# A change to a kernel

A Trainium2 kernel in raw Bass. Each change is traced through the code before it is run; then its result is given, and at the end why.

## The inputs

From the reference program:

~~~python
kernel_name = 'mk_prb_d1_jaxref_r4_a3a1dd'
~~~

The reference program's inputs, by name, type and shape:

~~~text
L0_attn_x: float32 [2, 2048, 256]
L0_attn_Wqk_t: float32 [256, 256]
L0_attn_Wv_t: float32 [256, 256]
L0_attn_Wo_t: float32 [256, 256]
L0_attn_tau_t: float32 [16, 1, 1]
L0_attn_Wqk_c: float32 [256, 256]
L0_attn_Wv_c: float32 [256, 256]
L0_attn_Wo_c: float32 [256, 256]
L0_attn_tau_c: float32 [8, 1, 1]
L0_attn_ln1_w: float32 [256]
L0_attn_ln1_b: float32 [256]
L0_attn_ln2_w: float32 [256]
L0_attn_ln2_b: float32 [256]
L0_attn_gamma1: float32 [256]
L0_attn_gamma2: float32 [256]
L0_ffn_router_W: float32 [256, 8]
L0_ffn_router_b: float32 [8]
L0_ffn_W1: float32 [8, 256, 1024]
L0_ffn_b1: float32 [8, 1024]
L0_ffn_W2: float32 [8, 1024, 256]
L0_ffn_b2: float32 [8, 256]
~~~

## The kernel

This version passes the check below. Parts that the changes do not touch are left out, as marked.

~~~python
from contextlib import ExitStack
import numpy as np
import concourse.bass as bass
from concourse import mybir
F32 = mybir.dt.float32
F32R = mybir.dt.float32r
I32 = mybir.dt.int32
U32 = mybir.dt.uint32
ALU = mybir.AluOpType
ACT = mybir.ActivationFunctionType
AX = mybir.AxisListType
P = 128
EPS = 1e-5
def at_least(eng, sem, value):
    if isinstance(value, int) and value <= 0:
        return
    eng.wait_ge(sem, value)
def apart(eng):
    eng.nop(nofuse=True)
def build(nc, x, Wqk_t, Wv_t, Wo_t, tau_t, Wqk_c, Wv_c, Wo_c, tau_c, ln1_w, ln1_b, ln2_w, ln2_b,
          gamma1, gamma2, router_W, router_b, W1, b1, W2, b2, out):
    NB, S, D = x.shape
    H = tau_t.shape[0]
    CH = tau_c.shape[0]
    DH = D // H
    CD = D // CH
    NE, _, F = W1.shape
    KC = D // P
    FC = F // P
    TOK = NB * S
    TILES = TOK // P
    TB = S // P
    GT = 4
    GROUPS = TILES // GT
    GN = GT * P
    GB = GROUPS // NB
    HC = P // DH
    SLOT_TILES = (TOK - NE) // P + NE
    VW = DH + 1
    NCHUNK = S // 512
    QK_SCALE = 1.0 / float(np.sqrt(DH))
    CQ_SCALE = 1.0 / float(np.sqrt(S))
    xt = x.rearrange("b (t p) d -> p (b t) d", p=P)
    outt = out.rearrange("b (t p) d -> p (b t) d", p=P)
    q_parts = nc.dram_tensor("q_parts", [2, NB * D, S], F32).ap()
    w_parts = nc.dram_tensor("w_parts", [2, NB * H, S], F32).ap()
    x_slots = nc.dram_tensor("x_slots", [SLOT_TILES * P, D], F32).ap()
    y_slots = nc.dram_tensor("y_slots", [SLOT_TILES * P, D], F32).ap()
    xn_rows = nc.dram_tensor("xn_rows", [P, TILES, D], F32).ap()
    b1_cols = nc.dram_tensor("b1_cols", [NE, P, FC], F32).ap()
    with ExitStack() as ctx:
        def sb(name, shape, dt=F32):
            return ctx.enter_context(nc.sbuf_tensor(name, shape, dt))
        def sem(name):
            return ctx.enter_context(nc.semaphore(name))
        ps = ctx.enter_context(nc.psum_tensor("ps", [P, 8, 512], F32))
# ... lines 57 to 68 stand in the diff
        wqkc = sb("wqkc", [P, KC, D])
        woc = sb("woc", [P, KC, D])
        wvcT = sb("wvcT", [P, KC, D])
        l1w = sb("l1w", [P, KC])
        l1b = sb("l1b", [P, KC])
        l2w = sb("l2w", [P, D])
        l2b = sb("l2b", [P, D])
        g1r = sb("g1r", [P, D])
        g2r = sb("g2r", [P, D])
        tau_e = sb("tau_e", [P, NB * H])
        tauc = sb("tauc", [P, KC])
        ones = sb("ones", [P, P])
        blockones = sb("blockones", [P, P])
        diag = sb("diag", [P, CD])
        gate = sb("gate", [P, TILES])
        pos_u = sb("pos_u", [P, TILES], U32)
        emap = sb("emap", [1, SLOT_TILES], I32)
        nhalf = sb("nhalf", [P, GT])
        mv1 = sb("mv1", [P, 2, GT, 2])
        mv2 = sb("mv2", [P, 2, GT, 2])
        st1 = sb("st1", [P, 2, GT, 6])
        ve1 = sb("ve1", [P, 2, GT])
        ve2 = sb("ve2", [P, 2, GT])
        rs1 = sb("rs1", [P, 2, GT])
        rs2 = sb("rs2", [P, 2, GT])
        xg = sb("xg", [P, 2, GT, D])
        mid = ctx.enter_context(ExitStack())
        stat = mid.enter_context(nc.sbuf_tensor("stat", [P, 2, S], F32R))
        mov = mid.enter_context(nc.sbuf_tensor("mov", [P, 2, S // 2], F32R))
        work = mid.enter_context(nc.sbuf_tensor("work", [P, 9952], F32))
        def views(area):
            at = [0]
            def take(shape, dt=F32):
                n = int(np.prod(shape))
                words = n if dt == F32 else n // 2
                v = area[:, at[0]:at[0] + words]
                at[0] += words
                assert at[0] <= area.shape[1], at[0]
                if dt != F32:
                    v = v.bitcast(dt)
                if len(shape) > 1:
                    names = "abcdef"[:len(shape)]
                    v = v.rearrange("p (" + " ".join(names) + ") -> p " + " ".join(names),
# ... lines 112 to 118 stand in the diff
        aT = take([2, KC, GN])
        qp = views(XN_REST)([2, 2, KC, GN])
        take = views(early[:, :])
        wqk = take([KC, D])
        wv = take([KC, D])
        wvc = take([KC, D])
        take = views(early[:, :])
        xs = take([3, D])
        b2s = take([3, D])
        take = views(work[:, :])
        Vh = take([2, TB, VW])
        lent = take([2 * 2 * GN])
        wp = views(lent)([2, 2, GN])
        take_b = views(lent)
        osb = take_b([2, 512])
        hT = take_b([FC, P])
# ... lines 135 to 141 stand in the diff
        qr = take_b([KC, GN])
        wf = take_b([GN])
        wr = take_b([GN])
        spare = take([3 * GN])
        take_b = views(spare)
        lg = take_b([TILES, NE])
        ex = take_b([TILES, NE])
        mask = take_b([TILES, NE])
        cnt = take_b([TILES, NE])
        cum = take_b([TILES, NE])
# ... lines 152 to 156 left out
        s32 = take([4, TILES])
# ... lines 158 to 166 left out
        b1T = take([NE * FC])
# ... lines 168 to 187 left out
        xn_kept = [sem("xn_kept0"), sem("xn_kept1")]
# ... lines 189 to 196 left out
        v_taken = sem("v_taken")
# ... lines 198 to 215 left out
        v_copied = sem("v_copied")
        tau_bits = tau_e[:, :].bitcast(I32)
        HALF = P // 2
        AUX = 3 * DH
# ... lines 220 to 224 left out
        def fill_stack(sp, i, hh):
            r0 = i * 2 * DH + hh * DH
            w = w_parts[:, bass.ds(i * 2 + hh, 1), :].rearrange("c h n -> (c h) n")
            for r in range(2):
                at = r * HALF
                for k, part in enumerate((0, 0, 1)):
                    sp.dma_start(stat_raw[at + k * DH:at + (k + 1) * DH, hh], q_parts[part, bass.ds(r0, DH), :]
                                 ).then_inc(stack_loaded[hh], 16)
                for k, part in enumerate((0, 1, 0)):
                    sp.dma_start(mov_raw[at + k * DH:at + (k + 1) * DH, hh].rearrange("d (k n) -> d k n", k=2),
                                 q_parts[part, bass.ds(r0, DH), :].rearrange("d (k r n) -> d r k n", r=2, k=2)[:, r]
                                 ).then_inc(stack_loaded[hh], 16)
                sp.dma_start(stat_raw[at + AUX + 2:at + AUX + 4, hh], w).then_inc(stack_loaded[hh], 16)
# ... lines 238 to 245 stand in the diff
            @block.sync
            def _(sp):
                def load_x(G, par):
                    at_least(sp, xn_ready, G - 1)
                    sp.dma_start(xg[:, par], xt[:, bass.ds(G * GT, GT), :]).then_inc(xload[par], 16)
                def keep(G, par):
                    sp.wait_ge(xn_ready, G + 1)
                    sp.dma_start(XN[:, bass.ds(G * GT, GT), :], xng[:, par]).then_inc(xn_kept[par], 16)
                    sp.dma_start(xn_rows[:, bass.ds(G * GT, GT), :], xng[:, par]).then_inc(xn_kept[par], 16)
                def store_q(G, par):
                    b, tok = G // GB, (G % GB) * GN
                    sp.wait_ge(q_split, G + 1)
                    for part in range(2):
                        sp.dma_start(q_parts[part, bass.ds(b * D, D), bass.ds(tok, GN)]
                                     .rearrange("(c p) n -> p c n", p=P), qp[:, par, part]).then_inc(q_stored[par], 16)
                def store_w(G, par):
                    b, tok = G // GB, (G % GB) * GN
                    sp.wait_ge(w_split, G + 1)
                    for c in range(KC):
                        sp.dma_start(w_parts[:, bass.ds(b * H + c * HC, HC), bass.ds(tok, GN)].rearrange("c h n -> h c n"),
# ... lines 266 to 277 left out
                for b in range(NB):
                    const(tau_e[:, b * H:(b + 1) * H], tau_t.rearrange("h a b -> (h a b)").partition_broadcast(P))
# ... lines 280 to 285 left out
                sp.dma_start(b1row[0:NE * FC], b1.rearrange("e (c p) -> (e c) p", p=P)).then_inc(turned_loaded, 16)
# ... lines 287 to 311 left out
            def _(pool):
                nc.gpsimd.memset(nhalf[:, :], -0.5)
                nc.gpsimd.memset(zero, 0.0).then_inc(zero_made, 1)
                nc.gpsimd.memset(ident[:, :], 0.0)
                nc.gpsimd.memset(ones[:, :], 1.0)
                nc.gpsimd.memset(tri, 1.0)
# ... lines 318 to 324 stand in the diff
                                        base=0, pattern=[[-1, P]], channel_multiplier=1)
                nc.gpsimd.affine_select(out=tri, in_=tri, compare_op=ALU.is_gt, fill=0.0,
                                        base=0, pattern=[[1, P]], channel_multiplier=-1)
                nc.gpsimd.affine_select(out=sel[:, 0:HC], in_=sel[:, 0:HC], compare_op=ALU.is_ge, fill=0.0,
                                        base=0, pattern=[[-DH, HC]], channel_multiplier=1)
# ... lines 330 to 334 left out
                nc.gpsimd.affine_select(out=sel[:, 0:HC], in_=sel[:, 0:HC], compare_op=ALU.is_ge, fill=0.0,
                                        base=DH - 1, pattern=[[DH, HC]], channel_multiplier=-1)
# ... lines 337 to 350 left out
                def back(G, par):
# ... lines 352 to 357 left out
                    at_least(pool, w_stored[par], 2 * 16 * (G // 2))
# ... lines 359 to 366 left out
                def group(G, par, last=False):
# ... lines 368 to 370 left out
                    if not isinstance(G, int) or G >= 2:
# ... lines 372 to 385 left out
                pool.wait_ge(v_taken, 2 * GB)
# ... lines 387 to 392 left out
            def _(dve):
                def stats_x(G, par):
# ... lines 395 to 407 left out
                    nc.vector.tensor_scalar(ve1[:, par], mv1[:, par, :, 1], EPS, None, ALU.add).then_inc(var1_ready, 1)
                def make_xn(G, par):
# ... lines 410 to 429 left out
                    nc.vector.tensor_scalar(ve2[:, par], mv2[:, par, :, 1], EPS, None, ALU.add).then_inc(var2_ready, 1)
# ... lines 431 to 463 left out
                nc.vector.tensor_tensor(lg, ps[:, 2, 0:TILES * NE].rearrange("p (t e) -> p t e", e=NE),
                                        rb.unsqueeze(1).broadcast_to([P, TILES, NE]), ALU.add).then_inc(lg_ready, 1)
# ... lines 466 to 478 left out
            def _(act):
                def take_turned(G, par, k):
                    act.wait_ge(tr_ready, 4 * G + k + 1)
                    if k == 0:
                        at_least(act, router_done, G - 1)
                    if k == 2:
                        at_least(act, v_ready, 2 * (G - 1))
                    if k < 2:
                        nc.scalar.copy(xnT[:, par, k], ps[:, k]).then_inc(tr_taken, 1)
# ... lines 488 to 490 left out
                def take_q(G, par):
                    for M in range(KC):
                        act.wait_ge(q_ready, 2 * G + M + 1)
                        if M == 0:
                            at_least(act, q_split, G)
                            at_least(act, w_ready, G)
                        nc.scalar.activation(sq[:, M], ps[:, 3 + M], ACT.Square)
                        nc.scalar.copy(qf[:, M], ps[:, 3 + M]).then_inc(q_taken, 1)
# ... lines 499 to 507 stand in the diff
                    nc.scalar.copy(wf[0:64], ps[0:64, 7]).then_inc(w_taken, 1)
                def group(G, par, last=False):
                    take_q(G, par)
                    if not last:
# ... lines 512 to 531 left out
                nc.scalar.copy(b1T, ps[:, 0, 0:NE * FC]).then_inc(b1_copied, 1)
                nc.scalar.copy(wvcT[:, :, :], ps[:, 1].rearrange("p (a b) -> p a b", a=KC))
            @block.tensor
            def _(pe):
                def turn(G, par, k):
# ... lines 537 to 541 left out
                    at_least(pe, tr_taken, 4 * G + k - 1)
                    for t in range(GT):
                        last = nc.tensor.transpose(ps[:, k % 2, t * P:(t + 1) * P],
                                                   src[:, par, t, (k % 2) * P:(k % 2 + 1) * P], ident[:, :])
                    last.then_inc(tr_ready, 1)
                def router(G, par):
                    pe.wait_ge(tr_taken, 4 * G + 2)
                    for t in range(GT):
                        for c in range(KC):
                            last = nc.tensor.matmul(ps[:, 2, bass.ds((G * GT + t) * NE, NE)],
# ... lines 552 to 554 left out
                def product_q(G, par):
                    pe.wait_ge(tr_taken, 4 * G + 4)
                    for M in range(KC):
                        at_least(pe, q_taken, 2 * (G - 1) + M + 1)
# ... lines 559 to 570 left out
                def product_w(G):
                    pe.wait_ge(q_taken, 2 * G + 2)
                    at_least(pe, w_taken, G)
# ... lines 574 to 603 left out
                nc.tensor.transpose(ps[:, 0, 0:NE * FC], b1row[0:NE * FC], ident[0:NE * FC, 0:NE * FC])
                for d in range(KC):
                    for k in range(KC):
                        last = nc.tensor.transpose(ps[:, 1, (d * KC + k) * P:(d * KC + k + 1) * P],
                                                   wvc[:, k, d * P:(d + 1) * P], ident[:, :])
                last.then_inc(b1_turned, 1)
        take_w = views(XNW[:, :])
        w1s = take_w([3, KC, F])
        w2s = take_w([3, FC, D])
        b1s = take([3, FC])
        take_s = views(spare)
        xsT = take_s([3, KC, P])
        ysb = take_s([3, D])
        PAIRS = NB * H // 2
# ... lines 618 to 624 stand in the diff
        logits_ready = sem("logits_ready")
        probs_ready = sem("probs_ready")
        av_done = sem("av_done")
        o_cleared = sem("o_cleared")
        o_copied = sem("o_copied")
        rec_ready = sem("rec_ready")
        ring_ready = sem("ring_ready")
        ring_taken = sem("ring_taken")
        y_ready = sem("y_ready")
        y_taken = sem("y_taken")
        y_stored = [sem(f"y_stored{k}") for k in range(3)]
        scattered = sem("scattered")
        def ring_base(i, experts):
            if isinstance(i, int) and i == 0:
                return 0
# ... lines 640 to 667 stand in the diff
            return RING + (first + k) % 2
        x_again = [sem("x_again0"), sem("x_again1")]
        xn_back = sem("xn_back")
        with nc.Block() as block:
            @block.sync
            def _(sp):
                def load_stack(i, hh):
                    at_least(sp, logits_ready, 2 * (STEPS * (i - 1) + TB * (hh + 1)))
                    fill_stack(sp, i, hh)
                def load_tile(i, tt):
                    n = 3 * (i - FIRST) + tt
                    at_least(sp, y_taken, n - 2)
                    e = sp.value_load(emap[0:1, bass.ds(n, 1)], min_val=0, max_val=NE - 1)
                    def get(dst, src):
                        sp.dma_start(dst, src).then_inc(tile_loaded[tt], 16)
                    get(xs[:, tt], x_slots[bass.ds(n * P, P), :])
                    get(w1s[:, tt], W1[bass.ds(e, 1)].rearrange("e (c p) f -> p (e c) f", p=P))
                    get(b1s[:, tt], b1_cols[bass.ds(e, 1)].rearrange("e p c -> (e p) c"))
                    get(w2s[:, tt], W2[bass.ds(e, 1)].rearrange("e (c p) n -> p (e c) n", p=P))
                    get(b2s[:, tt], b2[bass.ds(e, 1), :].broadcast_to([P, D]))
# ... lines 688 to 702 left out
                for i in range(FIRST - 1):
# ... lines 704 to 707 left out
                sp.wait_ge(scattered, 16 * TILES)
                for tt in range(3):
                    load_tile(FIRST, tt)
                load_stack(FIRST, 0)
                load_stack(FIRST, 1)
# ... lines 713 to 722 left out
                for tt, groups in ((0, (0, 1, 6, 7)), (1, (2, 3)), (2, (4, 5))):
                    sp.wait_ge(y_taken, 3 * (PAIRS - 1 - FIRST) + tt + 1)
                    for G in groups:
                        at = slice(G * GT, (G + 1) * GT)
                        sp.dma_start(XN[:, at], xn_rows[:, at]).then_inc(xn_back, 16)
            @block.gpsimd
            def _(pool):
                def copy_v(i, hh):
                    at_least(pool, av_done, STEPS * (i - 1) + TB * (hh + 1))
                    apart(pool)
                    fill_v(i, hh)
                def store_y(i, tt):
                    n = 3 * (i - FIRST) + tt
                    pool.wait_ge(y_taken, n + 1)
                    pool.dma_start(y_slots[bass.ds(n * P, P), :], ysb[:, tt]).then_inc(y_stored[tt], 16)
                pool.wait_ge(routed, 1)
                pool.wait_ge(slots_zeroed, 16)
                for par in range(2):
                    pool.wait_ge(xn_kept[par], 32 * GROUPS // 2)
                for t in range(TILES):
                    if t == TILES // 2:
                        copy_v(1, 0)
                    nc.gpsimd.indirect_dma_start(x_slots, bass.IndirectOffsetOnAxis(ap=pos_u[:, t:t + 1], axis=0),
                                                 XN[:, t], None).then_inc(scattered, 16)
                copy_v(1, 1)
                for i in range(2, FIRST + 1):
                    copy_v(i, 0)
                    copy_v(i, 1)
                with pool.Fori(FIRST, PAIRS - 1) as i:
# ... lines 752 to 756 left out
                for tt in range(3):
                    store_y(PAIRS - 1, tt)
                for tt in range(3):
                    pool.wait_ge(y_stored[tt], 16 * (PAIRS - FIRST))
            @block.scalar
            def _(act):
                head_scale = act.alloc_register("head_scale")
                def body(i, route=False):
                    for s in range(STEPS):
                        g = STEPS * i + s
                        if route and s == 2:
                            act.wait_ge(logits_shifted, 1)
                            nc.scalar.activation(ex, lg, ACT.Exp).then_inc(logits_exp, 1)
                        if s % TB == 0:
                            act.reg_load(head_scale, tau_bits[0:1, bass.ds(2 * i + s // TB, 1)])
# ... lines 772 to 783 stand in the diff
            @block.vector
            def _(dve):
                nc.vector.memset(ps[:, AV], 0.0).then_inc(o_cleared, 1)
                def take_o(i, hh):
                    head = 2 * i + hh
                    dve.wait_ge(av_done, TB * (head + 1))
                    nc.vector.tensor_copy(osb[:, hh], ps[:, AV]).then_inc(o_copied, 1)
                def norm(i, experts, use, hh, shift):
                    head = 2 * (i + shift) + hh
                    k = use[("o", hh, shift)]
                    t4 = ps[:, bank(i, k)].rearrange("p (k j c) -> p j k c", k=4, j=NCHUNK)
                    dve.wait_ge(ring_ready, ring_base(i, experts) + k + 1)
                    r = rec[:, hh].rearrange("p (j k) -> p j k", j=NCHUNK)
# ... lines 797 to 831 stand in the diff
                    ins.then_inc(dve_route_step, 1)
                    dve.wait_ge(dve_route_step, n[0])
                def over_experts(v):
                    return v.unsqueeze(2).broadcast_to([P, TILES, NE])
                def over_tiles(v):
                    return v.unsqueeze(1).broadcast_to([P, TILES, NE])
# ... lines 838 to 842 left out
                mark(nc.vector.tensor_reduce(sm, ex, AX.X, ALU.add))
# ... lines 844 to 849 left out
                mark(nc.vector.tensor_scalar(s8[:, 0], io_e, float(NE), None, ALU.add))
                mark(nc.vector.scalar_tensor_tensor(lg, lg, -float(NE), over_tiles(s8[:, 0]), ALU.mult, ALU.add))
# ... lines 852 to 854 left out
                mark(nc.vector.tensor_copy(cnt, ps[:, Y, TILES * NE:2 * TILES * NE].rearrange("p (t e) -> p t e", e=NE)))
                for e in range(NE):
                    last = nc.vector.tensor_tensor_scan(cum[:, :, e], ones[:, 0:TILES], cnt[:, :, e], 0.0,
                                                        ALU.mult, ALU.add)
                mark(last)
                mark(nc.vector.tensor_scalar(s8[:, 1], cum[:, TILES - 1], float(P - 1), None, ALU.add))
# ... lines 861 to 863 left out
                mark(nc.vector.tensor_tensor_scan(s8[:, 3], ones[:, 0:NE], s8[:, 2], 0.0, ALU.mult, ALU.add))
# ... lines 865 to 867 left out
                mark(nc.vector.tensor_tensor(cum, cum, over_tiles(s8[:, 5]), ALU.add))
                mark(nc.vector.tensor_tensor(cum, ps[:, Y, 0:TILES * NE].rearrange("p (t e) -> p t e", e=NE), cum, ALU.add))
                mark(nc.vector.tensor_tensor(cum, cum, mask, ALU.mult))
                mark(nc.vector.tensor_reduce(mx, cum, AX.X, ALU.add))
# ... lines 872 to 874 left out
                mark(nc.vector.tensor_reduce(ek1[0:1], ek[0:1], AX.X, ALU.add))
                mark(nc.vector.tensor_scalar(ek1[0:1], ek1[0:1], float(NE - 1), None, ALU.min))
                mark(nc.vector.tensor_copy(emap[:, :], ek1[0:1]))
                nc.vector.tensor_copy(pos_u[:, :], mx).then_inc(routed, 1)
                dve.wait_ge(late_loaded, 16 * N_LATE)
                mark(nc.vector.tensor_tensor(wo[:, :, :], wo[:, :, :],
# ... lines 881 to 892 stand in the diff
            def _(pe):
                def logits(i, s):
                    hh, m = s // TB, s % TB
                    g = STEPS * i + s
                    if m == 0:
                        pe.wait_ge(stack_loaded[hh], 16 * STACK_DMAS * (i + 1))
                    for half in range(2):
                        at_least(pe, probs_ready, 2 * g + half - 1)
                        for r in range(2):
                            rows = slice(r * HALF, r * HALF + ROWS)
                            last = nc.tensor.matmul(ps[:, 2 * half + r], stat[rows, hh, m * P:(m + 1) * P],
                                                    mov[rows, hh, half * 512:(half + 1) * 512], start=True, stop=True,
                                                    tile_position=(r * HALF, 0))
                        last.then_inc(logits_ready, 1)
                def values(i, s):
                    hh, m = s // TB, s % TB
                    g = STEPS * i + s
                    if m == 0:
                        pe.wait_ge(v_copied, 2 * i + hh + 1)
                        at_least(pe, o_copied, 2 * i + hh)
# ... lines 913 to 919 stand in the diff
                    pe.wait_ge(o_copied, 2 * (i + shift) + hh + 1)
                    for c in range(4):
# ... lines 922 to 934 stand in the diff
                            picks, n = mask.rearrange("p t e -> p (t e)"), TILES * NE
# ... lines 936 to 979 stand in the diff
        late = sb("late", [P, 15616])
        take = views(late[:, :])
        AT = take([2, KC, GN])
        a2g = take([2, GT, D])
        a2T = take([KC, TOK])
        a2s = take([2, KC, GN])
        take_m = views(XN_REST)
        gram = take_m([NB, KC, D])
        t1 = take_m([NB, KC, D])
        rr = take_m([NB, KC, D])
        mb = take_m([NB, KC, D])
        pblk = take([NB, KC, P])
        dd = take([NB, KC, CD])
        dm = take([NB, KC, CD])
        ll = take([NB, KC, CD])
        c4 = take([NB, 3, KC])
# ... lines 996 to 1035 left out
        with nc.Block() as block:
            @block.sync
            def _(sp):
                def load(G, par):
                    sp.wait_ge(x_added, G - 1)
                    sp.dma_start(xg[:, par], xt[:, bass.ds(G * GT, GT), :]).then_inc(x_again[par], 16)
                def store(G):
                    sp.wait_ge(fin_taken, 2 * G + 2)
                    sp.dma_start(outt[:, bass.ds(G * GT, GT), :], XN[:, bass.ds(G * GT, GT)]).then_inc(out_stored, 16)
# ... lines 1045 to 1051 left out
            def _(pool):
# ... lines 1053 to 1055 left out
                def add_x(G, par):
# ... lines 1057 to 1059 left out
                    nc.gpsimd.tensor_tensor(xv, xv, xg[:, par], ALU.add).then_inc(x_added, 1)
# ... lines 1061 to 1071 left out
            def _(act):
                def take_at(G, par):
                    for c in range(KC):
# ... lines 1075 to 1077 left out
                        nc.scalar.copy(AT[:, par, c], ps[:, c]).then_inc(ring3_taken, 1)
                def take_a2(G, par):
                    for c in range(KC):
                        act.wait_ge(ring3_ready, use_a2(G) + c + 1)
                        nc.scalar.copy(a2T[:, c, bass.ds(G * GN, GN)], ps[:, c]).then_inc(ring3_taken, 1)
# ... lines 1083 to 1085 left out
                def take_gram(b):
                    act.wait_ge(gram_done, GB * (b + 1))
                    bank = ps[:, 4 + b].rearrange("p (c n) -> p c n", c=KC)
                    nc.scalar.copy(gram[:, b], bank).then_inc(gram_copied, 1)
                    act.wait_ge(corner_turned, b + 1)
                    nc.scalar.copy(gram[:, b, 1, 0:P], bank[:, 1, 0:P]).then_inc(gram_copied, 1)
                def take_t(b):
                    act.wait_ge(t_ready, b + 1)
                    nc.scalar.copy(t1[:, b].rearrange("p c n -> p (c n)"), ps[:, T_BANK[b]]).then_inc(t_copied, 1)
# ... lines 1095 to 1097 left out
                def take_r(b):
                    act.wait_ge(r_ready, b + 1)
                    nc.scalar.copy(rr[:, b].rearrange("p c n -> p (c n)"), ps[:, R_BANK[b]]).then_inc(r_copied, 1)
                def stage_f(G, par):
                    at_least(act, fin_ready, 2 * (G - 1))
                    nc.scalar.copy(a2s[:, par], a2T[:, :, bass.ds(G * GN, GN)]).then_inc(staged, 1)
# ... lines 1104 to 1128 left out
            def _(dve):
# ... lines 1130 to 1141 left out
                def make_x1(G, par):
                    for k in range(2):
                        dve.wait_ge(wo_ready, 2 * G + k + 1)
                        xv = XN[:, bass.ds(G * GT + 2 * k, 2)]
                        nc.vector.tensor_tensor(xv, ps[:, 2 + k].rearrange("p (t d) -> p t d", t=2), xv,
                                                ALU.add).then_inc(x1_ready, 1)
# ... lines 1148 to 1156 left out
                    nc.vector.tensor_scalar(ve1[:, par], mv1[:, par, :, 1], EPS, None, ALU.add).then_inc(var3_ready, 1)
# ... lines 1158 to 1172 left out
                def mark(ins):
                    n[0] += 1
                    ins.then_inc(alg_step, 1)
# ... lines 1176 to 1214 left out
                def final(G, par):
                    add_expert(G, par)
                    for k in range(2):
                        dve.wait_ge(fin_ready, 2 * G + k + 1)
                        xv = XN[:, bass.ds(G * GT + 2 * k, 2)]
                        nc.vector.tensor_tensor(xv, ps[:, FIN[par] + k].rearrange("p (t d) -> p t d", t=2), xv,
                                                ALU.add).then_inc(fin_taken, 1)
# ... lines 1222 to 1237 left out
                dve.wait_ge(gathered, 16 * TILES)
# ... lines 1239 to 1248 left out
                        final(2 * it + par, par)
            @block.tensor
            def _(pe):
                def turn_a(G):
                    b, t0 = G // GB, (G % GB) * GT
# ... lines 1254 to 1260 stand in the diff
                    pe.wait_ge(ring3_taken, use_a(G) + 2)
                    for k in range(2):
                        at_least(pe, x1_ready, 2 * (G - 1) + k + 1)
                        for t in range(2):
                            for c in range(KC):
# ... lines 1266 to 1269 left out
                def turn_a2(G, par):
                    pe.wait_ge(a2_ready, G + 1)
                    for c in range(KC):
                        pe.wait_ge(ring3_taken, use_a2(G) + c - 1)
                        for t in range(GT):
                            last = nc.tensor.transpose(ps[:, c, t * P:(t + 1) * P], a2g[:, par, t, c * P:(c + 1) * P],
                                                       ident[:, :])
                        last.then_inc(ring3_ready, 1)
                def gram_of(G, par):
                    pe.wait_ge(a2_ready, G + 1)
                    bank = ps[:, 4 + G // GB]
                    for t in range(GT):
                        nc.tensor.matmul(bank[:, 0:D], a2g[:, par, t, 0:P], a2g[:, par, t],
                                         start=False, stop=False, skip_group_check=True)
                        last = nc.tensor.matmul(bank[:, D + P:2 * D], a2g[:, par, t, P:D], a2g[:, par, t, P:D],
                                                start=False, stop=False, skip_group_check=True)
                    last.then_inc(gram_done, 1)
                def corner(b):
                    pe.wait_ge(gram_copied, 2 * b + 1)
                    nc.tensor.transpose(ps[:, 4 + b, D:D + P], gram[:, b, 0, P:D], ident[:, :]).then_inc(corner_turned, 1)
# ... lines 1290 to 1296 left out
                def product_dots(b):
                    pe.wait_ge(t_copied, b + 1)
                    at_least(pe, alg_shifted, b)
# ... lines 1300 to 1399 left out
~~~

## The check

Each version is built for the chip and then run in the instruction-level simulator with its race detector on. The run must end, and the outputs must be finite and agree with the reference within bounds. A version can fail by a data race, a semaphore race, a deadlock, NaN or inf, wrong values, a read of memory that it has not written, or a refusal by the build. The simulator fills memory that was never written with NaN and refuses most reads of bytes that still belong to an earlier tile.

## Change 1, to the kernel above

~~~diff
--- before.py
+++ after.py
@@ -57,12 +57,11 @@
         XNW = sb("XNW", [P, 3 * 2 * KC * F])
         XN = XNW[:, 0:TILES * D].rearrange("p (t d) -> p t d", t=TILES)
         XN_REST = XNW[:, TILES * D:]
-        Aflat = sb("A", [P, NB * H * TB * DH])
-        A_heads = Aflat[:, :].rearrange("p (b t h d) -> p b t h d", b=NB, t=TB, h=H)
-        A_rows = Aflat[:, :].rearrange("p (b t n) -> p b t n", b=NB, t=TB)
-        Vflat = sb("V", [P, NB * H * TB * VW])
-        V = Vflat[:, :].rearrange("p (h m d) -> p h m d", h=NB * H, m=TB)
-        YG = Vflat[:, 0:TILES * D].rearrange("p (t d) -> p t d", t=TILES)
+        shared = sb("shared", [P, TILES * D])
+        Vflat = sb("V", [P, NB * TB * D])
+        V = Vflat[:, :].rearrange("p (b m h d) -> p b m h d", b=NB, m=TB, h=H)
+        A_rows = Vflat[:, :].rearrange("p (b t n) -> p b t n", b=NB, t=TB)
+        YG = shared[:, :].rearrange("p (t d) -> p t d", t=TILES)
         ident = sb("ident", [P, P])
         early = sb("early", [P, 3 * KC * D])
         wo = sb("wo", [P, KC, D])
@@ -112,7 +111,9 @@
                                     **{k: s for k, s in zip(names, shape)})
                 return v
             return take
-        take = views(Aflat[:, :])
+        DEEP = 4
+        probs = views(shared[:, :])([DEEP, S])
+        take = views(shared[:, :])
         xng = take([2, GT, D])
         zg = take([2, GT, D])
         xnT = take([2, KC, GN])
@@ -135,7 +136,6 @@
         rec = take([2, TB])
         scale = take([2])
         big = take([2 * S])
-        probs = big.rearrange("p (a b) -> p a b", a=2)
         take_b = views(big)
         qf = take_b([KC, GN])
         sq = take_b([KC, GN])
@@ -238,8 +238,9 @@
                 sp.dma_start(mov_raw[at + AUX:at + AUX + 2, hh].rearrange("d (k n) -> d k n", k=2),
                              w.rearrange("d (k r n) -> d r k n", r=2, k=2)[:, r]).then_inc(stack_loaded[hh], 16)
         def fill_v(i, hh):
-            nc.gpsimd.tensor_copy(Vh[:, hh], V[:, bass.ds(2 * i + hh, 1)].rearrange("p h m d -> p (h m) d")
-                                  ).then_inc(v_copied, 1)
+            head = 2 * i + hh
+            nc.gpsimd.tensor_copy(Vh[:, hh, :, 0:DH], V[:, bass.ds(head // H, 1), :, bass.ds(head % H, 1)]
+                                  .rearrange("p b m h d -> p (b h m) d")).then_inc(v_copied, 1)
         N_CONST = 8 + NB
         N_LATE = 7 + CH
         with nc.Block() as block:
@@ -318,7 +319,7 @@
                 nc.gpsimd.memset(sel[:, 0:HC], -0.5)
                 nc.gpsimd.memset(sel[:, HC:], 0.0)
                 nc.gpsimd.memset(blockones[:, :], 1.0)
-                nc.gpsimd.memset(V[:, :, :, DH:VW], 1.0)
+                nc.gpsimd.memset(Vh[:, :, :, DH:VW], 1.0)
                 nc.gpsimd.iota(io_i[0:1], pattern=[[1, SLOT_TILES]], base=0, channel_multiplier=0).then_inc(pool_step, 1)
                 pool.wait_ge(pool_step, 1)
                 nc.gpsimd.affine_select(out=ident[:, :], in_=ident[:, :], compare_op=ALU.not_equal, fill=1.0,
@@ -499,9 +500,8 @@
                 def take_v(G, k):
                     b, m0 = G // GB, (G % GB) * GT
                     act.wait_ge(v_ready, 2 * G + k + 1)
-                    nc.scalar.copy(
-                        V[:, bass.ds(b * H, H), bass.ds(m0 + 2 * k, 2), 0:DH].rearrange("p h m d -> p m h d"),
-                        ps[:, 5 + k].rearrange("p (m h d) -> p m h d", m=2, h=H)).then_inc(v_taken, 1)
+                    nc.scalar.copy(A_rows[:, bass.ds(b, 1), bass.ds(m0 + 2 * k, 2)].rearrange("p b m n -> p (b m n)"),
+                                   ps[:, 5 + k]).then_inc(v_taken, 1)
                 def take_w(G, par):
                     act.wait_ge(w_ready, G + 1)
                     at_least(act, w_split, G)
@@ -618,7 +618,7 @@
         STEPS = 2 * TB
         FIRST = PAIRS - SLOT_TILES // 3
         assert SLOT_TILES == 3 * (PAIRS - FIRST)
-        SUBS = 10
+        ROUNDS = STEPS // 2
         TILE_DMAS = 5
         AV, Y, RING = 4, 5, 6
         tile_loaded = [sem(f"tile_loaded{k}") for k in range(3)]
@@ -640,28 +640,30 @@
             if not experts:
                 return 2 * i - 1
             return 2 * FIRST - 1 + 32 * (i - FIRST)
-        def plan(i, experts):
-            steps = []
-            for s in range(STEPS):
-                uses = []
-                if experts and s < 3 * SUBS:
-                    sub = s % SUBS
-                    if sub == 0:
-                        uses += [("x", s // SUBS, 0), ("x", s // SUBS, 1)]
-                    elif sub <= FC:
-                        uses += [("h", s // SUBS, sub - 1)]
-                if s == 1 and not (isinstance(i, int) and i == 0):
-                    uses += [("o", 1, -1)]
-                if s == TB + 1:
-                    uses += [("o", 0, 0)]
-                steps.append(uses)
+        def plain_plan(i):
+            steps = [[] for _ in range(STEPS)]
+            if not (isinstance(i, int) and i == 0):
+                steps[1].append(("o", 1, -1))
+            steps[TB + 1].append(("o", 0, 0))
             return steps
+        def expert_plan():
+            rounds = [[] for _ in range(ROUNDS)]
+            for tt in range(3):
+                at = 5 * tt
+                rounds[at] += [("x", tt, 0), ("x", tt, 1)]
+                for r in range(4):
+                    rounds[at + 1 + r] += [("h", tt, 2 * r), ("h", tt, 2 * r + 1)]
+                    rounds[at + 2 + r] += [("y", tt, 2 * r), ("y", tt, 2 * r + 1)]
+            rounds[0].append(("o", 1, -1))
+            rounds[ROUNDS // 2].append(("o", 0, 0))
+            return [sorted(r, key=lambda u: "xhyo".index(u[0])) for r in rounds]
         def use_numbers(uses_by_step):
             table, k = {}, 0
             for uses in uses_by_step:
                 for u in uses:
-                    table[u] = k
-                    k += 1
+                    if u[0] != "y":
+                        table[u] = k
+                        k += 1
             return table
         def bank(i, k):
             first = 0 if isinstance(i, int) and i == 0 else 1
@@ -772,12 +774,14 @@
                         for half in range(2):
                             act.wait_ge(logits_ready, 2 * g + half + 1)
                             if half == 0:
-                                at_least(act, av_done, g - 1)
-                            nc.scalar.activation(probs[:, s % 2, half * 1024:(half + 1) * 1024],
+                                at_least(act, av_done, g - DEEP + 1)
+                            nc.scalar.activation(probs[:, s % DEEP, half * 1024:(half + 1) * 1024],
                                                  ps[:, 2 * half:2 * half + 2].rearrange("p a b -> p (a b)"),
                                                  ACT.Exp, scale=head_scale
                                                  ).then_inc(probs_ready, 1)
                 act.wait_ge(scales_made, 1)
+                for par in range(2):
+                    act.wait_ge(xn_kept[par], 32 * GROUPS // 2)
                 body(0, route=True)
                 with act.Fori(1, PAIRS) as i:
                     body(i)
@@ -797,35 +801,46 @@
                     nc.vector.reciprocal(r, t4[:, :, :, DH]).then_inc(rec_ready, 1)
                     dve.wait_ge(rec_ready, head + 1)
                     nc.vector.tensor_tensor(
-                        A_heads[:, bass.ds(head // H, 1), :, bass.ds(head % H, 1)]
+                        V[:, bass.ds(head // H, 1), :, bass.ds(head % H, 1)]
                         .rearrange("p b (j k) h d -> p (b h j) k d", j=NCHUNK),
                         t4[:, :, :, 0:DH], r.unsqueeze(3).broadcast_to([P, NCHUNK, 4, DH]), ALU.mult
                     ).then_inc(ring_taken, 1)
-                def body(i, experts):
-                    uses = plan(i, experts)
+                def plain_body(i):
+                    uses = plain_plan(i)
                     use = use_numbers(uses)
                     for s in range(STEPS):
                         if s == 0 and not (isinstance(i, int) and i == 0):
                             take_o(i - 1, 1)
                         if s == TB:
                             take_o(i, 0)
-                        for u in uses[s]:
+                        for kind, a, b in uses[s]:
+                            norm(i, False, use, a, b)
+                def expert_body(i):
+                    rounds = expert_plan()
+                    use = use_numbers(rounds)
+                    for n in range(ROUNDS):
+                        if n == 0:
+                            take_o(i - 1, 1)
+                        if n == ROUNDS // 2:
+                            take_o(i, 0)
+                        for u in rounds[n]:
                             kind, a, b = u
-                            k = use[u]
                             if kind == "o":
-                                norm(i, experts, use, a, b)
-                                continue
-                            dve.wait_ge(ring_ready, ring_base(i, experts) + k + 1)
-                            if kind == "x":
-                                nc.vector.tensor_copy(xsT[:, a, b], ps[:, bank(i, k), 0:P]).then_inc(ring_taken, 1)
+                                norm(i, True, use, a, b)
+                            elif kind == "y":
+                                if b == FC - 1:
+                                    dve.wait_ge(y_ready, 3 * (i - FIRST) + a + 1)
+                                    at_least(dve, y_stored[a], 16 * (i - FIRST))
+                                    nc.vector.tensor_tensor(ysb[:, a], ps[:, Y, 0:D], b2s[:, a], ALU.add
+                                                            ).then_inc(y_taken, 1)
                             else:
-                                nc.vector.tensor_scalar(hT[:, b], ps[:, bank(i, k), 0:P], b1s[:, a, b:b + 1], 0.0,
-                                                        ALU.add, ALU.max).then_inc(ring_taken, 1)
-                        if experts and s < 3 * SUBS and s % SUBS == SUBS - 1:
-                            tt = s // SUBS
-                            dve.wait_ge(y_ready, 3 * (i - FIRST) + tt + 1)
-                            at_least(dve, y_stored[tt], 16 * (i - FIRST))
-                            nc.vector.tensor_tensor(ysb[:, tt], ps[:, Y, 0:D], b2s[:, tt], ALU.add).then_inc(y_taken, 1)
+                                k = use[u]
+                                dve.wait_ge(ring_ready, ring_base(i, True) + k + 1)
+                                if kind == "x":
+                                    nc.vector.tensor_copy(xsT[:, a, b], ps[:, bank(i, k), 0:P]).then_inc(ring_taken, 1)
+                                else:
+                                    nc.vector.tensor_scalar(hT[:, b], ps[:, bank(i, k), 0:P], b1s[:, a, b:b + 1], 0.0,
+                                                            ALU.add, ALU.max).then_inc(ring_taken, 1)
                 n = [0]
                 def mark(ins):
                     n[0] += 1
@@ -881,12 +896,12 @@
                                              g1r[:, :].unsqueeze(1).broadcast_to([P, KC, D]), ALU.mult))
                 mark(nc.vector.tensor_scalar(tauc[:, :], tauc[:, :], CQ_SCALE, None, ALU.mult))
                 mark(nc.vector.tensor_reduce(diag[:, :], ident[:, :].rearrange("p (a b) -> p b a", b=CD), AX.X, ALU.add))
-                body(0, False)
+                plain_body(0)
                 with dve.Fori(1, FIRST) as i:
-                    body(i, False)
-                body(FIRST, True)
+                    plain_body(i)
+                expert_body(FIRST)
                 with dve.Fori(FIRST + 1, PAIRS) as i:
-                    body(i, True)
+                    expert_body(i)
                 take_o(PAIRS - 1, 1)
                 norm(PAIRS, True, {("o", 1, -1): 0}, 1, -1)
             @block.tensor
@@ -913,7 +928,7 @@
                     pe.wait_ge(probs_ready, 2 * g + 2)
                     for j in range(NCHUNK):
                         last = nc.tensor.matmul(ps[32 * j:32 * j + VW, AV], Vh[:, hh, m],
-                                                probs[:, s % 2, j * 512:(j + 1) * 512],
+                                                probs[:, s % DEEP, j * 512:(j + 1) * 512],
                                                 start=(m == 0), stop=(m == TB - 1), tile_position=(0, 32 * j))
                     last.then_inc(av_done, 1)
                 def turn_o(i, k, hh, shift):
@@ -922,13 +937,13 @@
                         last = nc.tensor.transpose(ps[:, bank(i, k), c * P:(c + 1) * P],
                                                    osb[:, hh, c * P:(c + 1) * P], ident[:, :])
                     last.then_inc(ring_ready, 1)
-                def body(i, experts, last_one=False, route=False):
-                    uses = plan(i, experts)
+                def plain_body(i, route=False):
+                    uses = plain_plan(i)
                     use = use_numbers(uses)
                     for s in range(STEPS):
                         if s + 1 < STEPS:
                             logits(i, s + 1)
-                        elif not last_one:
+                        else:
                             logits(i + 1, 0)
                         if route and s == 10:
                             pe.wait_ge(mask_ready, 1)
@@ -936,44 +951,59 @@
                             nc.tensor.matmul(ps[:, Y, 0:n], tri, picks, start=True, stop=True)
                             nc.tensor.matmul(ps[:, Y, n:2 * n], ones[:, :], picks, start=True, stop=True
                                              ).then_inc(ranks_ready, 1)
-                        sub, tt = s % SUBS, s // SUBS
                         for u in uses[s]:
-                            kind, a, b = u
-                            k = use[u]
-                            at_least(pe, ring_taken, ring_base(i, experts) + k - 1)
-                            if kind == "o":
-                                turn_o(i, k, a, b)
-                            elif kind == "x":
-                                if b == 0:
-                                    pe.wait_ge(tile_loaded[a], 16 * TILE_DMAS * (i - FIRST + 1))
-                                nc.tensor.transpose(ps[:, bank(i, k), 0:P], xs[:, a, b * P:(b + 1) * P],
-                                                    ident[:, :]).then_inc(ring_ready, 1)
-                            else:
-                                if b == 0:
-                                    pe.wait_ge(ring_taken, ring_base(i, experts) + use[("x", a, 1)] + 1)
-                                for c in range(KC):
-                                    last = nc.tensor.matmul(ps[:, bank(i, k), 0:P], w1s[:, a, c, b * P:(b + 1) * P],
-                                                            xsT[:, a, c], start=(c == 0), stop=(c == KC - 1))
-                                last.then_inc(ring_ready, 1)
-                        if experts and tt < 3 and sub >= 2:
-                            c = sub - 2
-                            pe.wait_ge(ring_taken, ring_base(i, experts) + use[("h", tt, c)] + 1)
-                            if c == 0:
-                                at_least(pe, y_taken, 3 * (i - FIRST) + tt)
-                            ins = nc.tensor.matmul(ps[:, Y, 0:D], hT[:, c], w2s[:, tt, c],
-                                                   start=(c == 0), stop=(c == FC - 1))
-                            if c == FC - 1:
-                                ins.then_inc(y_ready, 1)
+                            at_least(pe, ring_taken, ring_base(i, False) + use[u] - 1)
+                            turn_o(i, use[u], u[1], u[2])
                         values(i, s)
+                def expert(i, u, use):
+                    kind, a, b = u
+                    if kind == "y":
+                        pe.wait_ge(ring_taken, ring_base(i, True) + use[("h", a, b)] + 1)
+                        if b == 0:
+                            at_least(pe, y_taken, 3 * (i - FIRST) + a)
+                        ins = nc.tensor.matmul(ps[:, Y, 0:D], hT[:, b], w2s[:, a, b],
+                                               start=(b == 0), stop=(b == FC - 1))
+                        if b == FC - 1:
+                            ins.then_inc(y_ready, 1)
+                        return
+                    k = use[u]
+                    at_least(pe, ring_taken, ring_base(i, True) + k - 1)
+                    if kind == "o":
+                        turn_o(i, k, a, b)
+                    elif kind == "x":
+                        if b == 0:
+                            pe.wait_ge(tile_loaded[a], 16 * TILE_DMAS * (i - FIRST + 1))
+                        nc.tensor.transpose(ps[:, bank(i, k), 0:P], xs[:, a, b * P:(b + 1) * P],
+                                            ident[:, :]).then_inc(ring_ready, 1)
+                    else:
+                        if b == 0:
+                            pe.wait_ge(ring_taken, ring_base(i, True) + use[("x", a, 1)] + 1)
+                        for c in range(KC):
+                            last = nc.tensor.matmul(ps[:, bank(i, k), 0:P], w1s[:, a, c, b * P:(b + 1) * P],
+                                                    xsT[:, a, c], start=(c == 0), stop=(c == KC - 1))
+                        last.then_inc(ring_ready, 1)
+                def expert_body(i, last_one=False):
+                    rounds = expert_plan()
+                    use = use_numbers(rounds)
+                    for n in range(ROUNDS):
+                        logits(i, 2 * n + 1)
+                        for u in rounds[n]:
+                            expert(i, u, use)
+                        if n + 1 < ROUNDS:
+                            logits(i, 2 * n + 2)
+                        elif not last_one:
+                            logits(i + 1, 0)
+                        values(i, 2 * n)
+                        values(i, 2 * n + 1)
                 logits(0, 0)
                 pe.wait_ge(o_cleared, 1)
-                body(0, False, route=True)
+                plain_body(0, route=True)
                 with pe.Fori(1, FIRST) as i:
-                    body(i, False)
-                body(FIRST, True)
+                    plain_body(i)
+                expert_body(FIRST)
                 with pe.Fori(FIRST + 1, PAIRS - 1) as i:
-                    body(i, True)
-                body(PAIRS - 1, True, True)
+                    expert_body(i)
+                expert_body(PAIRS - 1, True)
                 at_least(pe, ring_taken, ring_base(PAIRS, True) - 1)
                 turn_o(PAIRS, 0, 1, -1)
         mid.close()
@@ -1254,7 +1284,8 @@
                     for c in range(KC):
                         at_least(pe, ring3_taken, use_a(G) + c - 1)
                         for t in range(GT):
-                            last = nc.tensor.transpose(ps[:, c, t * P:(t + 1) * P], A_rows[:, b, t0 + t, c * P:(c + 1) * P],
+                            last = nc.tensor.transpose(ps[:, c, t * P:(t + 1) * P],
+                                                       A_rows[:, b, t0 + t, c * P:(c + 1) * P],
                                                        ident[:, :])
                         last.then_inc(ring3_ready, 1)
                 def project(G, par):
~~~

### Trace

1. Hunks, in order.
- Buffers: `Aflat` goes; new `shared` [P, TILES*D]; `V` is laid out (b m h d) without the ones column; `A_rows` is a view of `Vflat`; `YG` moves to `shared`.
- `DEEP = 4`; `probs` [4, S] over `shared`; `xng`, `zg`, `xnT`, `aT` move to `shared`.
- The old `probs` view of `big` goes.
- `fill_v` copies only columns 0:DH of `Vh`.
- The ones memset moves from `V` to `Vh[:, :, :, DH:VW]`.
- `take_v` writes `A_rows` flat.
- `SUBS` becomes `ROUNDS`; new `plain_plan`, `expert_plan`; "y" uses take no ring number.
- ACT: `probs` ring of 4, `av_done` threshold changed, new `xn_kept` waits.
- DVE: `norm` writes into `V`; bodies split.
- PE: `values` indexes `s % DEEP`; bodies split, new order; `turn_a` only reformatted.

2. Sizes. The tail list names groups 0..7, so GROUPS=8, TILES=32, TOK=4096. Four column tiles in `values` give NCHUNK=4, S=2048, NB=2, TB=16, STEPS=32, ROUNDS=16. `KC` = 2 (banks `3 + M`, one bank viewed as KC×D), D=256. The old plan has SUBS=10 with h at subs 1..FC and y at subs 2..9, so FC=8, NE=8 from `s8`. SLOT_TILES = 4088//128 + 8 = 39, PAIRS−FIRST = 13. `tau_t` is [16, 1, 1], so H=16, DH=16, PAIRS=16, FIRST=3, VW=17; `AUX + 4 = 3*DH + 4` fits HALF=64.

3. Space. `shared` is 32×256 = 8192 words. `probs` takes 4×2048 = 8192. `xng`, `zg`, `xnT`, `aT` take 2048 each, 8192 total; both `take` asserts hold exactly. Old `Aflat` was 8192, old `V` 8704, new `V` 8192: the total shrinks by 512 words.

4. Layouts. `ps[:, 5 + k]` holds (m h d) with m=2, 512 words; `A_rows[b, m0+2k : +2]` is 2×256 contiguous words in (m, h d) order, equal to V's (b m h d). `fill_v` source merges (b h m) with b, h of size 1, giving [P, 16, 16], matching `Vh[:, hh, :, 0:DH]`. `norm` writes `V[b, :, h]` as (j k)=t, d, the same addresses `A_heads` had relative to `A_rows`. Shapes agree. `head // H` and `head % H` on a loop register already appear in `norm`.

5. Ones column. `Vh` is the first take of `work`, 544 words, with no printed alias in `work`; it is memset once on Pool in block 1 and `fill_v` never touches column DH. Do two Pool writes clash? The memset covers column 16, the first `fill_v` columns 0:16, disjoint bytes. PE reads it in block 2 after `v_copied`, which a later Pool instruction increments.

6. `norm` now overwrites V in place: has `fill_v` read that head first? Head h: `fill_v` incs `v_copied` to h+1; `values` waits `v_copied >= 2i+hh+1`, incs `av_done`; `take_o` waits `av_done >= TB*(head+1)`; `turn_o` waits `o_copied`; `norm` waits `ring_ready`. The read is complete before the write. Other heads' `fill_v` reads (heads h+1, h+2, ...) sit at different h columns, interleaved at 16-word runs but disjoint. The first `fill_v` calls near line 385 wait `v_taken >= 2*GB`, covering batch 0, which holds heads 0 and 1; later heads are copied in block 2.

7. `probs` overlays `xng`. The last DMA readers of `xng` are the two `keep` DMAs. Per parity: 4 groups × 2 DMAs × 16 = 128; the wait is `32 * 8 // 2` = 128 on each semaphore, the full count. ACT waits on both before `body(0)`. `zg`, `xnT`, `aT` are read by engines in block 1 only; `XN` for the scatter lives in `XNW`, untouched. The old `probs` region (`qf`, `sq`, `wf`) is simply left free.

8. `YG` in `shared`. The gather lines are left out; `gathered` is waited on in block 3. If the gathers are in block 3, the last `probs` readers are block-2 matmuls. Pool's printed block-2 tail ends with the `y_stored` waits and issues no gather. `A_rows` in V no longer shares bytes with `YG`, so `turn_a` reads are free of the gathers.

9. `probs` ring. Step g writes slot g%4 (STEPS=32 is a multiple of 4); the previous reader is `values(g-4)`, which brings `av_done` to g−3 = g−DEEP+1. g=0..3: no wait; g=4: `av_done >= 1`; g=511: 508. Correct.

10. Ring numbering. Per expert pair: 3×(2 x + 8 h) + 2 o = 32, equal to the constant in `ring_base`. Round contents: 0: x00, x01, o(1,−1); 1: h00, h01; 2: h02, h03, y00, y01; 4: h06, h07, y04, y05; 5: x10, x11, y06, y07; 6: h10, h11; 8: h14, h15, y12, y13, o(0,0); 15: y26, y27 (at=10, r=3: index 15, in range). PE and DVE build the same table and order. Bank reuse: use k waits `ring_taken >= base+k−1`, use k−2 released; parity holds since bases are odd.

11. `hT` overwrite: h10 in round 6 writes `hT[:, 0]` after PE's `ring_ready` from a matmul issued after y00..y07; the Trainium skill, TensorE page, states matmuls complete in program order. `hT[:, 6]` for tile 1 comes in round 9, after y06 in round 5. Bank Y: y10 (round 7) waits `y_taken >= 3(i−FIRST)+1`, given by DVE in round 5. One accumulation group at a time lives in Y. `xsT[:, a]` is rewritten a pair later behind `ring_ready`.

12. Deadlock on PE↔ACT. Round n: `logits(2n+1)` waits `probs_ready >= 2g+half−1`, ACT step 2n, needing `av_done >= 2n−3`, met. `logits(2n+2)` needs ACT step 2n+1, needing `av_done >= 2n−2` locally; 2n values are done. `values(2n+1)` needs ACT step 2n+1, done. No cycle.

13. PE↔DVE. Round 0: DVE `take_o(i−1,1)` needs `av_done >= 32i`, given in the previous round 15; PE's `turn_o` then passes `o_copied >= 2i`. Round 8: `take_o(i,0)` needs 32i+16, given in round 7; `values(i,16)` waits `o_copied >= 2i+1`. Round 5: DVE takes x10, x11, then waits `y_ready`, which PE gives after `ring_taken` for h07 from round 4. x10 waits `tile_loaded[1]`, whose `load_tile` needs `y_taken >= n−2`, tile 1 of the previous pair, finished in its round 10.

14. SP and Pool queues. `logits(i,16)` is issued in round 7, needing stack 1 of pair i, which waits on logits of pair i−1. `logits(i+1,0)` in round 15 needs `load_stack(i+1,0)`, waiting on `logits(i,15)`, round 7. The loop orders at lines 713–722 and 752–756 are left out. y completions fall after 10, 20, 30 values, against steps 9, 19, 29 before, so their positions relative to `av_done` 16 and 32 are unchanged: y0 < 16 < y1 < y2 < 32. The tail `take_o(15,1)`, `turn_o(16,...)`, `norm` use base 5+416=421, unchanged.

15. Weighing. No fault certain on any schedule was found. The riskiest new accesses are ACT's first `probs` write over `xng`, closed by `act.wait_ge(xn_kept[par], 128)`, and `norm`'s in-place write to V, closed by the `v_copied` chain. Residual risk lies in the omitted queue orders, the gather into `YG`, and the build's handling of the new register-indexed access patterns. The forecast is a pass.

Verdict before the run: it passes the check (chance of passing: 72 in 100).

### Result

The version passed the check. It also gave the right result on a Trainium2 chip.

## Why change 1 passed

A near version failed with a data race:

~~~text
RaceCondition: Single-core race (core 0)
WRITE(shared) without proper synchronization with prior op READ(shared) that updates xn_kept1 to 128, but this WRITE only waited on xn_kept1 >= 96. The prior op is SDMA packets on HWDGE queue of SP (qSPDynamicHW) engines 0,1,2,3,4,5,6,7,8,9,10,11,12,13,14,15 (#73 on engine 0).
Prior Instruction I-218 :  SP DMACopy out=[dt.float32@xn_rows_set+7168:[[8192, 128], [1, 1024]]] in=[dt.float32@shared_set+1024:[[8192, 128], [1, 1024]]] queue=qSPDynamicHW mode=Copy oob_is_err=True cce_op=AluOpType.bypass single_packet=False ant_dge_precooked=True  update:S[xn_kept1]+=16
[cut]
~~~

From that version to this one:

~~~diff
--- before.py
+++ after.py
@@ -781,4 +781,6 @@
                                                  ).then_inc(probs_ready, 1)
                 act.wait_ge(scales_made, 1)
+                for par in range(2):
+                    act.wait_ge(xn_kept[par], 32 * GROUPS // 2)
                 body(0, route=True)
                 with act.Fori(1, PAIRS) as i:
~~~

The exposed place is `probs = views(shared[:, :])([DEEP, S])`, which lies over `xng`. In the earlier kernel `probs` was a view of `big`, so ACT's Exp writes did not touch the bytes that `keep` reads.

The message names that reader: an SP DMA to `xn_rows_set+7168` (group 7 × 1024 words) from `shared_set+1024`, which is `xng[:, 1]`. Words 1024 to 2047 are also the second half of `probs` slot 0. The racing write is cut from the message; it is likely that `ACT.Exp` activation in `body(0, route=True)`.

Each parity has 4 groups × 2 DMAs × 16 = 128 increments. The near version's writer was ordered only after `xn_kept1 >= 96`, which is groups 1, 3 and 5, through lines left out. So the end of the first block did not cover group 7's DMAs for the checker.

The rule comes from the Trainium skill, "DMA: Bandwidth & Descriptors": the ordering a kernel has for a DMA is its completion semaphore at the full count. The message agrees. `act.wait_ge(xn_kept[par], 32 * GROUPS // 2)` waits for 128 on both parities, the total of all increments, so no partial count can meet it. On a chip, the near version could store probabilities into `xn_rows`; not run.

The trace in hindsight. No step's conclusion was found false. One wording in step 8 was: `A_rows` "no longer" sharing bytes with `YG` is wrong, since in the earlier kernel `A_rows` lay in `Aflat` and `YG` in `Vflat`, so they did not share bytes before either. Step 7 decided it: it named the `keep` DMAs as readers of `xng` and counted 128, the value in the message. The step 8192 and the count 1024 in the message agree with TILES × D and GT × D from the sizes of step 2; NE=8 came from the name `s8` and DH=16 from the shape of `tau_t`. Resting on left-out lines: step 6 (the first `fill_v` calls), step 7 (readers of `zg`, `xnT`, `aT`), step 8 (the gather into `YG`), step 14 (SP and Pool loop orders). The pass settles, for this run, the gather, those queue orders and the build of the register-indexed patterns; the chip run gave the right result separately.

To carry over. When a change moves a buffer onto SBUF bytes that an earlier phase's DMAs read, check that the new first writer is ordered after the completion of those DMAs, for example by a wait for the full count of their completion semaphores, the last trip included. Here the end of the block did not stand in for that wait.
